# A change to a kernel

A Trainium2 kernel in raw Bass. Each change is traced through the code before it is run; then its result is given, and at the end why.

## The inputs

From the reference program:

~~~python
kernel_name = 'mk_adj_preln_d1_adj_r2_5f6166'
_drawn_inputs = setup_inputs
def setup_inputs(seed: int=0):
    np.random.seed(seed)
    _w = jnp.asarray
    def _rec_inputs():
        import jax
        import jax.numpy as jnp
        _gk = jax.random.key(seed)
        x = 7.22e-05 + 1 * jax.random.normal(jax.random.fold_in(_gk, 1), (64, 128, 1024), jnp.float32)
        _a = jax.random.bernoulli(jax.random.fold_in(_gk, 2), 0.03125, (128, 128))
        _a = jnp.logical_or(_a, jnp.swapaxes(_a, -1, -2))
        _a = jnp.logical_or(_a, jnp.eye(128, dtype=bool))
        _af = _a.astype(jnp.float32)
        _af = _af * jax.random.uniform(jax.random.fold_in(_gk, 3), (128, 128), jnp.float32, 0.05, 0.27663)
        adj = _af
        return (x, adj)
    x, adj = _rec_inputs()
    def _L0_gnn_setup():
        import jax, jax.numpy as jnp
        import numpy as np
        N, B, T = (1024, 16, 128)
        key = jax.random.key(seed)
        k1, k2, k3, k4 = jax.random.split(key, 4)
        x = jax.random.normal(k1, (B, T, N), dtype=jnp.float32)
        weight = jax.random.normal(k2, (T, T), dtype=jnp.float32) * (1.0 / np.sqrt(T))
        bias = jax.random.normal(k3, (T,), dtype=jnp.float32) * 0.01
        u = jax.random.uniform(k4, (N * N, 2), dtype=jnp.float32, minval=1e-06, maxval=1.0 - 1e-06)
        gumbel = -jnp.log(-jnp.log(u))
        return {'x': x, 'weight': weight, 'bias': bias, 'gumbel': gumbel}
    _L0_gnn_all = _L0_gnn_setup()
    _L0_gnn_in = {k: v for k, v in _L0_gnn_all.items() if k in ('bias', 'gumbel')}
    del _L0_gnn_all
    return {'x': x, 'adj': adj, 'L0_gnn_bias': _L0_gnn_in['bias'], 'L0_gnn_gumbel': _L0_gnn_in['gumbel']}
def setup_inputs(seed=0):
    import zlib
    import numpy as np
    out = dict(_drawn_inputs(seed))
    spreads = {}
    factors = {'L0_gnn_bias': 6.683, 'L0_gnn_gumbel': 5.902}
    for name, (base, spread) in spreads.items():
        noise = np.random.default_rng([zlib.crc32(name.encode()), seed]).standard_normal(out[name].shape)
        drawn = base * np.exp(spread * noise) if base else spread * noise
        out[name] = jnp.asarray(drawn.astype(out[name].dtype))
    for name, factor in factors.items():
        out[name] = (out[name] * factor).astype(out[name].dtype)
    return out
~~~

## The kernel

This version passes the check below. Parts that the changes do not touch are left out, as marked.

~~~python
from contextlib import ExitStack
import concourse.bass as bass
from concourse import mybir
ALU = mybir.AluOpType
ACT = mybir.ActivationFunctionType
AX_X = mybir.AxisListType.X
F32 = mybir.dt.float32
F16 = mybir.dt.float16
P = 128
BODY1 = 16
KEPT = (0, 8)
KEEP_AFTER = (4, 15)
POOL_SUMS = (0, 3, 6, 8, 12)
VECTOR_SUMS = (10, 12, 14)
VECTOR_ADD = 8
NORM_GROUPS = ((0, 2), (2, 2), (4, 4), (8, 4), (12, 2), (14, 2))
BODY = 8
RESIDENT = 0
GUMBEL_SLOTS = 7
POOL_MARGINS = 4
EPS = 1e-5
NORM_MIN = 1e-12
TINY = 1e-30
COMMON_SCALE = 0.125
W_SCALE = 1024.0
Y_SCALE = 256.0
A_SCALE = 2.0 ** 14
Q_MIN = 1e-6
def gnn_kernel(nc, x, adj, bias, gumbel, out):
    B, T, N = x.shape
    C = N // P
    H = 512
    TRIPS1, TRIPS = B // BODY1, B // BODY
    NG, HS = len(NORM_GROUPS), 8
    PAIRS = BODY // 2
    HC = C // 2
    NP, NT, NK = len(POOL_SUMS), BODY1 - len(POOL_SUMS), len(KEPT)
    TENSOR_SUMS = tuple(j for j in range(BODY1) if j not in POOL_SUMS)
    assert T == P and N == 2 * H and B % BODY == B % BODY1 == 0 and NK * TRIPS1 == TRIPS and PAIRS % 2 == 0 and RESIDENT == 0
    gumbel_rows = gumbel.rearrange("(c p d) g -> c p (d g)", p=P, d=N)
    bias_col = bias.rearrange("(t o) -> t o", o=1)
    with ExitStack() as ctx:
        def sb(name, shape, dt=F32):
            return ctx.enter_context(nc.sbuf_tensor(name, shape, dt))
        def sem(name):
            return ctx.enter_context(nc.semaphore(name))
        xring = sb("xring", [P, BODY, N])
        hring = sb("hring", [P, 5, N])
        ybuf = sb("ybuf", [P, 7, N])
        zbuf = sb("zbuf", [P, 4, N])
        obuf = sb("obuf", [P, 4, N])
# ... lines 52 to 54 left out
        ident = sb("ident", [P, P])
        ident16 = sb("ident16", [P, P], F16)
        ones = sb("ones", [P, P])
# ... lines 58 to 72 left out
        rstd = sb("rstd", [P, B])
        nbias = sb("nbias", [P, B])
        norm2 = sb("norm2", [P, C])
        rnorm = sb("rnorm", [P, C])
# ... lines 77 to 92 left out
        w_abs = obuf[:, 2, 0:P]
        adjm = xring[:, 0:4, :].bitcast(F16).rearrange("p a (b n) -> p (a b) n", b=2)
        nmask = xring[:, 4:8, :].bitcast(F16).rearrange("p a (b n) -> p (a b) n", b=2)
        S, sq, xn = (hring[:, k, :] for k in (2, 1, 3))
        x1 = ([xring[:, k, :] for k in range(8)] + [ybuf[:, k, :] for k in range(7)] + [obuf[:, 0, :]])
        gum7 = a16[:, :, :, :, :].bitcast(F32).rearrange("p k m c n -> p (k m c n)").rearrange(
            "p (r n) -> p r n", r=GUMBEL_SLOTS)
        gum = [gum7[:, k, :] for k in range(GUMBEL_SLOTS)] + [
            obuf[:, 2:4, :].rearrange("p a n -> p (a n)")]
        g0, g1 = ([g.rearrange("p (d g) -> p g d", g=2)[:, k, :] for g in gum] for k in (0, 1))
        margin = g0
        h1 = [hring[:, k, :] for k in range(4)] + [zbuf[:, k, :] for k in (1, 2, 3)] + [obuf[:, 1, :]]
        acc = zbuf[:, 0, :]
        def tile16(half, mat, k):
            return a16[:, half, mat, 2 * k:2 * k + 2, :].rearrange("p c n -> p (c n)")
        sim_flat = xring[:, 4:8, :].rearrange("p a n -> p (a n)")
        sim_start = [sum(C - 1 - m for m in range(k)) * P for k in range(C)]
        def sim_copy(k, c):
            a = sim_start[k] + (c - k - 1) * P
            return sim_flat[:, a:a + P]
# ... lines 113 to 116 left out
        rows_hi, rows_lo = xring[:, 4:8, :], xring[:, 0:4, :]
        spare = hring[:, 3:5, :].rearrange("p a (b n) -> p (a b) n", b=2)
        side = hring[:, 3, 0:H]
        x_first = {j: obuf[:, j % 4, :] for j in range(1, BODY)}
        z = zbuf[:, :, :].rearrange("p a (b n) -> p (a b) n", b=2)
        y16 = ybuf[:, :, :].bitcast(F16).rearrange("p a n -> p (a n)").rearrange(
            "p (q k u n) -> p q k u n", q=2, k=2, u=7)
# ... lines 124 to 126 left out
        LO, HI = slice(0, H), slice(H, N)
        ps = ctx.enter_context(nc.psum_tensor("ps", [P, 8, H], F32))
        pair = [ps[:, 2 * k:2 * k + 2, :].rearrange("p a n -> p (a n)") for k in range(4)]
        ps_avg = pair[0]
        ps_xw1 = pair[1]
        ps_w = ps[:, 7, :]
        ps_norm = [ps[:, 6 + half, 0:HC] for half in (0, 1)]
        ps_bc = pair[1]
        ps_sim = [pair[2], pair[0], pair[1]]
        ps_sym = [pair[1], pair[3], pair[2], pair[0]]
        ps_com = [pair[1], pair[0]]
        ps_diag = pair[2]
# ... lines 139 to 142 left out
        FIRST_OUT = ((0, LO, ps_a[0]), (1, LO, ps_b[0]), (0, HI, ps_d[0]), (1, HI, ps_a[1]))
# ... lines 144 to 158 left out
        s_pchain = sem("pool_chain")
        s_norm = sem("norms_ready")
        s_h = sem("h_ready")
        s_hpe = sem("h_summed_by_tensor")
        s_hpool = sem("h_summed_by_pool")
        s_xw1 = sem("xw1_ready")
        s_xw1used = sem("xw1_stored")
        s_mine = sem("h_summed_by_vector")
        s_S = sem("S_ready")
        s_sq = sem("sq_ready")
        s_n2 = sem("norm2_ready")
        s_n2s = sem("norm2_in_sbuf")
        s_rn = sem("rnorm_ready")
        s_bc = sem("rnorm_row_ready")
        s_xn = sem("xn_ready")
        s_sim = sem("sim_ready")
        s_simcopy = sem("sim_copied")
        s_margin = sem("margin_ready")
        s_pmargin = sem("margin_by_pool_ready")
        s_adj = sem("adj_ready")
# ... lines 179 to 204 left out
        s_xf = {j: sem(f"x_first_loaded{j}") for j in range(1, BODY)}
        s_first = sem("first_pair_block_read")
        s_fh = sem("first_h_ready")
# ... lines 208 to 223 left out
        def before(i, j):
            return sum(k not in EARLY for k in range(1, j)) if isinstance(i, int) and i == 0 else (
                (BODY - 1) * i + j - 1 - len(EARLY))
        def norm_group(j):
            return [a + n > j for a, n in NORM_GROUPS].index(True)
        GROUPS = ((0, 2), (2, 1), (3, 2), (5, 2))
        A12 = 6
        EARLY = (1, 4, 5)
        FIRST, SECOND = (0, A12, 1, 2), (3, 4, 5, 6)
        @block.sync
        def _(sp):
            for q in s_store:
                sp.sem_inc(q, 16)
            sp.dma_start(w[:], adj).then_inc(s_consts, 16)
            sp.dma_start(x1[0], x[0]).then_inc(s_x1[0], 16)
            sp.dma_start(x1[1], x[1]).then_inc(s_x1[1], 16)
            sp.dma_start(bias_sb[:], bias_col).then_inc(s_bias, 16)
            for j in range(2, BODY1):
                sp.dma_start(x1[j], x[j]).then_inc(s_x1[j], 16)
            def load1(i, j):
                sp.wait_ge(s_h, BODY1 * (i - 1) + j + 1)
                sp.dma_start(x1[j], x[BODY1 * i + j]).then_inc(s_x1[j], 16)
            def load_gumbel(c):
                sp.dma_start(gum[c], gumbel_rows[c]).then_inc(s_gum[c], 16)
            with sp.Fori(1, TRIPS1 - 1) as i:
                for j in range(BODY1):
                    load1(i, j)
            for j in range(BODY1):
                load1(TRIPS1 - 1, j)
            for c in range(C):
                load_gumbel(c)
            sp.wait_ge(s_hpe, NT * (TRIPS1 + 1) - 2)
            sp.dma_start(x_first[1], x[1]).then_inc(s_xf[1], 16)
            sp.wait_ge(s_adj, C)
            for j in range(2, BODY):
                if j == 5:
                    sp.wait_ge(s_fh, 1)
                if j > 5:
                    sp.wait_ge(s_hhi, j - 5)
                sp.dma_start(x_first[j], x[j]).then_inc(s_xf[j], 16)
            sp.wait_ge(s_t, 4)
            for j in (0, 1, 2, 3):
                sp.dma_start(xring[:, j, :], x[j]).then_inc(s_x2[j], 16)
            sp.wait_ge(s_alo, 11)
            for j in (4, 5, 6, 7):
                sp.dma_start(xring[:, j, :], x[j]).then_inc(s_x2[j], 16)
            def store_and_reload(i, j, more):
                sp.wait_ge(s_out, BODY * i + j + 1)
                sp.dma_start(out[BODY * i + j], o[j // 2 % 2][j % 2]).then_inc(s_store[j % 4], 16)
                if more:
                    sp.dma_start(xring[:, j, :], x[BODY * (i + 1) + j]).then_inc(s_x2[j], 16)
            with sp.Fori(0, TRIPS - 1) as i:
                for j in range(BODY):
                    store_and_reload(i, j, True)
            for j in range(BODY - 2):
                store_and_reload(TRIPS - 1, j, False)
            sp.wait_ge(s_end, 1)
            sp.dma_start(out[B - 1][:, HI], o[1][1][:, HI]).then_inc(s_store[3], 16)
            store_and_reload(TRIPS - 1, BODY - 2, False)
            sp.wait_ge(s_end, 2)
            sp.dma_start(out[B - 1][:, LO], o[1][1][:, LO]).then_inc(s_store[3], 16)
            for k, q in enumerate(s_store):
                sp.wait_ge(q, 16 * (B // 4 + (2 if k == 3 else 1)))
        @block.gpsimd
        def _(pool):
            nc.gpsimd.memset(neg_half[:], -0.5).then_inc(s_pchain, 1)
            nc.gpsimd.memset(eps[:], EPS).then_inc(s_pchain, 1)
            nc.gpsimd.memset(minus_one[:], -1.0).then_inc(s_pchain, 1)
            nc.gpsimd.memset(acc, 0.0).then_inc(s_pchain, 1)
            nc.gpsimd.memset(ones[:], 1.0).then_inc(s_pchain, 1)
            nc.gpsimd.memset(neg_quarter[:], -0.25).then_inc(s_pchain, 1)
            pool.wait_ge(s_pchain, 6)
            nc.gpsimd.affine_select(out=ident[:], in_=ones[:], compare_op=ALU.is_equal, fill=0.0, base=0,
                                    pattern=[[-1, P]], channel_multiplier=1).then_inc(s_ident, 1)
            pool.wait_ge(s_ident, 1)
            nc.gpsimd.tensor_copy(ident16[:], ident[:]).then_inc(s_ident, 1)
            def norms(i, g):
                i, g = i + g // NG, g % NG
                a, n = NORM_GROUPS[g]
                done = 6 + 3 * (NG * i + g)
                pool.wait_ge(s_mom, BODY1 * i + a + n)
                nc.gpsimd.tensor_tensor(var_eps[:, 0:n], moments[:, a:a + n, 1], eps[:, 0:n],
                                        ALU.add).then_inc(s_pchain, 1)
                nc.gpsimd.tensor_tensor(neg_mean[:, 0:n], moments[:, a:a + n, 0], minus_one[:, 0:n],
                                        ALU.mult).then_inc(s_pchain, 1)
                pool.wait_ge(s_pchain, done + 2)
                r = rstd[:, bass.ds(BODY1 * i + a, n)]
                nc.gpsimd.tensor_tensor(r, var_eps[:, 0:n], neg_half[:, 0:n], ALU.pow).then_inc(s_pchain, 1)
                pool.wait_ge(s_pchain, done + 3)
                nc.gpsimd.tensor_tensor(nbias[:, bass.ds(BODY1 * i + a, n)], neg_mean[:, 0:n], r,
                                        ALU.mult).then_inc(s_norm, 1)
                pool.wait_ge(s_norm, NG * (i + 1) + g + 1)
            def add(i, j):
                k = POOL_SUMS.index(j)
                pool.wait_ge(s_h, BODY1 * i + j + 1)
                pool.wait_ge(s_hpool, NP * (i + 1) + k)
                nc.gpsimd.tensor_tensor(acc, acc, h1[j % HS], ALU.add).then_inc(s_hpool, 1)
            pool.sem_inc(s_hpool, NP)
            pool.sem_inc(s_norm, NG)
            def sums(i):
                for g, (a, n) in enumerate(NORM_GROUPS):
                    norms(i, g + 1)
                    for j in range(a, a + n):
                        if j in POOL_SUMS:
                            add(i, j)
            norms(0, 0)
            pool.wait_ge(s_wchain, 5)
            nc.gpsimd.tensor_copy(w16[:, 0, :], w_inv[:]).then_inc(s_w16, 1)
            pool.wait_ge(s_w16, 1)
            nc.gpsimd.tensor_tensor(w16[:, 1, :], w_inv[:], w16[:, 0, :], ALU.subtract).then_inc(s_w16, 1)
            with pool.Fori(0, TRIPS1 - 1) as i:
                sums(i)
            last = TRIPS1 - 1
            norms(last, 1)
            add(last, 0)
            norms(last, 2)
            add(last, 3)
            norms(last, 3)
            norms(last, 4)
            norms(last, 5)
            add(last, 6)
            for half in (0, 1):
                cols = slice(half * HC, (half + 1) * HC)
                pool.wait_ge(s_n2s, half + 1)
                nc.gpsimd.tensor_tensor(rnorm[:, cols], norm2[:, cols], neg_half[:, cols], ALU.pow).then_inc(s_rn, 1)
            for c in range(C - POOL_MARGINS, C):
                pool.wait_ge(s_gum[c], 16)
                nc.gpsimd.tensor_tensor(margin[c], g1[c], g0[c], ALU.subtract).then_inc(s_pmargin, 1)
            def z_sums(r):
                pool.wait_ge(s_z, 2 * r + 2)
# ... lines 354 to 373 left out
        def _(act):
            def relu1(i, j):
                act.wait_ge(s_norm, NG * (i + 1) + norm_group(j) + 1)
                last = (j + BODY1 - HS) % BODY1
                trip = i + 1 if j >= HS else i
                if last in POOL_SUMS:
                    act.wait_ge(s_hpool, NP * trip + POOL_SUMS.index(last) + 1)
                else:
                    act.wait_ge(s_hpe, NT * trip + TENSOR_SUMS.index(last) + 1)
                t = BODY1 * i + j
                nc.scalar.activation(h1[j % HS], x1[j], ACT.Relu, bias=nbias[:, bass.ds(t, 1)],
                                     scale=rstd[:, bass.ds(t, 1)]).then_inc(s_h, 1)
            def keep(n):
                act.wait_ge(s_xw1, n + 1)
                nc.scalar.activation(xw_res[:, bass.ds(n, 1), :].rearrange("p a n -> p (a n)"),
                                     ps_xw1, ACT.Copy).then_inc(s_xw1used, 1)
            act.wait_ge(s_wchain, 5)
            nc.scalar.activation(w_unit[:], w_inv[:], ACT.Copy).then_inc(s_w, 1)
            act.sem_inc(s_xw1used, 1)
            act.sem_inc(s_v, 3)
            def relus(i, except_for=()):
                for j in range(BODY1):
                    if j not in except_for:
                        relu1(i, j)
                    if j in KEEP_AFTER and not (except_for and j == KEEP_AFTER[-1]):
                        keep(NK * i + KEEP_AFTER.index(j))
            with act.Fori(0, TRIPS1 - 1) as i:
                relus(i)
            relus(TRIPS1 - 1, VECTOR_SUMS)
            for half, m in enumerate((LO, HI)):
                act.wait_ge(s_S, half + 1)
                nc.scalar.activation(sq[:, m], S[:, m], ACT.Square, scale=1.0 / B).then_inc(s_sq, 1)
            keep(NK * TRIPS1 - 1)
            def relu2_wide(i, q, b):
                i, q = i + q // PAIRS, q % PAIRS
                j = 2 * q + b
                n = (BODY - 1) * i + j - 1
                first = isinstance(i, int) and i == 0 and j in x_first
                src = x_first[j] if first else xring[:, j, :]
                if first:
                    act.wait_ge(s_xf[j], 16)
                else:
                    act.wait_ge(s_x2[j], 16 * (i + 1))
                act.wait_ge(s_hlo, before(i, j) + 1)
                back = (3 if q == 1 else 2) if b == 0 else (1 if q == 0 else 2)
                act.wait_ge(s_xw2, n + 3 - back)
                t = BODY * i + j
                nc.scalar.activation(h32, src, ACT.Relu, bias=nbias[:, bass.ds(t, 1)],
                                     scale=rstd[:, bass.ds(t, 1)]).then_inc(s_h32, 1)
# ... lines 423 to 434 left out
            def z_of(i, q, b):
                i, q = i + q // PAIRS, q % PAIRS
                j, r = 2 * q + b, PAIRS * i + q
                if b == 0:
                    act.wait_ge(s_y, 4 * r + 4)
                if isinstance(i, int) and i == 0 and j == EARLY[1]:
                    src = xw_res[:, 0:1, :].rearrange("p a (m n) -> p (a m) n", m=2)
                elif j == RESIDENT:
                    src = xw_res[:, bass.ds(i, 1), :].rearrange("p a (m n) -> p (a m) n", m=2)
                else:
                    act.wait_ge(s_xw2, (BODY - 1) * i + j + 2)
                    src = ps_xw2.rearrange("p (m n) -> p m n", m=2)
                dst = z[:, 1:3, :] if b == 0 else z[:, 0:4:3, :]
                nc.scalar.activation(dst, src, ACT.Copy, scale=Y_SCALE / W_SCALE).then_inc(s_z, 1)
            def y_high_first(u):
                act.wait_ge(s_z, 2 if u >= 2 else 1)
                nc.scalar.activation(y16[:, 0, 0, u, :], z[:, (u + 1) % 4, :], ACT.Copy).then_inc(s_yhi, 1)
# ... lines 452 to 480 left out
            def act_pair(i, q, ahead1, ahead2):
                partial(i, q, 0)
                if ahead1:
                    z_of(i, q + 1, 0)
                    y_high(i, q + 1, 0)
                partial(i, q, 1)
                if ahead2:
                    relu2(i, q + 2, 0)
                partial(i, q, 2)
                if ahead1:
                    z_of(i, q + 1, 1)
                    y_high(i, q + 1, 1)
                if ahead2:
                    relu2(i, q + 2, 1)
                if ahead1:
                    y_high(i, q + 1, 2)
                    y_high(i, q + 1, 3)
            def copied(c):
                act.wait_ge(s_com, c + 1)
                nc.scalar.activation(count16[c][:, (c + 1) * P:], ps_com[c % 2][:, (c + 1) * P:],
                                     ACT.Copy).then_inc(s_copy, 1)
            z_of(0, 0, 0)
            def relu_first(j):
                act.wait_ge(s_xf[j], 16)
                if j > 1:
                    act.wait_ge(s_xw2, j)
                nc.scalar.activation(first_h[j], x_first[j], ACT.Relu, bias=nbias[:, j:j + 1],
                                     scale=rstd[:, j:j + 1]).then_inc(s_fh, 1)
            relu_first(1)
            y_high_first(0)
            y_high_first(1)
            for c in range(C - 1):
                act.wait_ge(s_sim, c + 1)
                a = sim_start[c]
                nc.scalar.activation(sim_flat[:, a:a + (C - 1 - c) * P], ps_sim[c % 3][:, (c + 1) * P:],
                                     ACT.Copy).then_inc(s_simcopy, 1)
            z_of(0, 0, 1)
            y_high_first(2)
# ... lines 519 to 548 left out
            def high(mat, src):
                nc.scalar.activation(a16[:, 0, mat, :, :], src, ACT.Copy).then_inc(s_ahi, 1)
# ... lines 551 to 599 left out
                act_pair(TRIPS - 1, q, q + 1 < PAIRS, q + 2 < PAIRS)
        @block.tensor
        def _(pe):
            pe.sem_inc(s_hpe, NT)
            pe.sem_inc(s_mm, 14)
            pe.sem_inc(s_xw2, 2)
            pe.wait_ge(s_wabs, 1)
# ... lines 607 to 610 left out
            for m in range(2):
                nc.tensor.matmul(ps_avg[:, m * H:m * H + P], zeros[:], ones[:], start=True, stop=True,
                                 skip_group_check=True)
            def stay_awake(dst, n, start=True):
                for _ in range(n):
                    nc.tensor.matmul(dst, zeros[:], ones[:], start=start, stop=True, skip_group_check=True)
            def bcast(dst, col, half):
                for c in range(half * HC, (half + 1) * HC):
                    mm = nc.tensor.matmul(dst[:, c * P:(c + 1) * P], col[:, c:c + 1].broadcast_to([P, P]), ident[:],
                                          start=True, stop=True, skip_group_check=True)
                return mm
            pe.wait_ge(s_w, 1)
            def kept(i, j):
                h = h1[j % HS]
                pe.wait_ge(s_h, BODY1 * i + j + 1)
                pe.wait_ge(s_xw1used, NK * i + KEPT.index(j) + 1)
                for c in range(C):
                    mm = nc.tensor.matmul(ps_xw1[:, c * P:(c + 1) * P], h[:, c * P:(c + 1) * P], w_unit[:],
                                          start=True, stop=True, skip_group_check=True)
                mm.then_inc(s_xw1, 1)
            def sums(i, except_for=()):
                for j in range(BODY1):
                    h = h1[j % HS]
                    skipped = sum(v < j for v in except_for)
                    if j in KEPT and not (except_for and j == KEPT[-1]):
                        kept(i, j)
                    if j in TENSOR_SUMS and j not in except_for:
                        pe.wait_ge(s_h, BODY1 * i + j + 1 - skipped)
                        for m in (LO, HI):
                            mm = nc.tensor.matmul(ps_avg[:, m], ident[:], h[:, m], start=False, stop=True,
                                                  skip_group_check=True)
                        mm.then_inc(s_hpe, 1)
            with pe.Fori(0, TRIPS1 - 1) as i:
                sums(i)
            sums(TRIPS1 - 1, VECTOR_SUMS)
            kept(TRIPS1 - 1, KEPT[-1])
            stay_awake(ps[:, 5, 0:P], 3)
            for half in (0, 1):
                pe.wait_ge(s_sq, half + 1)
                for k in range(HC):
                    c = half * HC + k
                    mm = nc.tensor.matmul(ps_norm[half][:, k:k + 1], sq[:, c * P:(c + 1) * P], ones[:, 0:1],
                                          start=True, stop=True, skip_group_check=True)
                mm.then_inc(s_n2, 1)
            stay_awake(ps[:, 5, 0:P], 7)
            pe.wait_ge(s_xw1used, NK * TRIPS1 + 1)
            for half in (0, 1):
                pe.wait_ge(s_rn, half + 1)
                bcast(ps_bc, rnorm, half).then_inc(s_bc, 1)
            def first_xw(j, chunks):
                pe.wait_ge(s_fh, EARLY.index(j) + 1)
                for c in chunks:
                    mm = nc.tensor.matmul(ps_xw2[:, c * P:(c + 1) * P], first_h[j][:, c * P:(c + 1) * P], w_unit[:],
                                          start=True, stop=True, skip_group_check=True)
                return mm
            for c in range(C):
                if c >= 3:
                    pe.wait_ge(s_adj, c - 2)
                for m in range(2):
                    if c == 0:
                        pe.wait_ge(s_xn, m + 1)
                    a, b = max(c * P, m * H), (m + 1) * H
                    if a < b:
                        mm = nc.tensor.matmul(ps_sim[c % 3][:, a:b], xn[:, c * P:(c + 1) * P], xn[:, a:b],
                                              start=True, stop=True, skip_group_check=True)
                if 1 <= c < 5:
                    last_xw = first_xw(1, (2 * c - 2, 2 * c - 1))
                    if c == 4:
                        last_xw.then_inc(s_xw2, 1)
                if c >= 1:
                    pe.wait_ge(s_simcopy, c)
                for k in range(c):
                    mm = nc.tensor.transpose(ps_sim[c % 3][:, k * P:(k + 1) * P], sim_copy(k, c), ident[:])
                mm.then_inc(s_sim, 1)
            def sym_start(c):
                if c % 2 == 0:
                    for m in (LO, HI):
                        nc.tensor.matmul(ps_sym[c % 4][:, m], ident16[:], adjm[:, c, m], start=True, stop=False,
                                         skip_group_check=True)
                nc.tensor.matmul(ps_sym[c % 4][:, c * P:(c + 1) * P], ident16[:], ident16[:],
                                 start=(c % 2 == 1), stop=False, skip_group_check=True)
# ... lines 692 to 827 left out
                def made(mat):
                    pe.wait_ge(s_alo, 9 + SECOND.index(mat))
# ... lines 830 to 882 left out
        def _(dve):
# ... lines 884 to 912 left out
            with dve.Fori(1, TRIPS1) as i:
                for q in range(BODY1 // 2):
                    stats_of(i, q)
            def margin_of(c):
                dve.wait_ge(s_gum[c], 16)
                nc.vector.tensor_tensor(margin[c], g1[c], g0[c], ALU.subtract).then_inc(s_margin, 1)
            mine = h1[VECTOR_SUMS[0] % HS]
            not_tensor = sum(j in TENSOR_SUMS for j in VECTOR_SUMS)
            dve.wait_ge(s_hpe, NT * TRIPS1 + TENSOR_SUMS.index(VECTOR_SUMS[0] - HS) + 1)
            done = 0
            for n, j in enumerate(VECTOR_SUMS):
                t = B - BODY1 + j
                dve.wait_ge(s_norm, NG * TRIPS1 + norm_group(j) + 1)
                nc.vector.tensor_scalar(x1[j], x1[j], rstd[:, t:t + 1], nbias[:, t:t + 1], ALU.mult,
                                        ALU.add).then_inc(s_mine, 1)
                done += 1
                dve.wait_ge(s_mine, done)
                if n == 0:
                    nc.vector.tensor_scalar(mine, x1[j], 0.0, None, ALU.max).then_inc(s_mine, 1)
                else:
                    nc.vector.scalar_tensor_tensor(out=mine, in0=x1[j], scalar=0.0, in1=mine, op0=ALU.max,
                                                   op1=ALU.add).then_inc(s_mine, 1)
                done += 1
                dve.wait_ge(s_mine, done)
                if n == 0:
                    dve.wait_ge(s_h, BODY1 * (TRIPS1 - 1) + VECTOR_ADD + 1)
                    nc.vector.tensor_tensor(mine, mine, h1[VECTOR_ADD % HS], ALU.add).then_inc(s_mine, 1)
                    done += 1
                    dve.wait_ge(s_mine, done)
                elif n == 1:
                    dve.wait_ge(s_hpool, NP * TRIPS1 + POOL_SUMS.index(6) + 1)
                    nc.vector.tensor_tensor(mine, mine, acc, ALU.add).then_inc(s_mine, 1)
                    done += 1
                    dve.wait_ge(s_mine, done)
            dve.wait_ge(s_hpe, NT * (TRIPS1 + 1) - not_tensor)
            for m in (LO, HI):
                nc.vector.tensor_tensor(S[:, m], ps_avg[:, m], mine[:, m], ALU.add).then_inc(s_S, 1)
            for half in (0, 1):
                margin_of(half)
                dve.wait_ge(s_n2, half + 1)
                nc.vector.tensor_scalar(norm2[:, half * HC:(half + 1) * HC], ps_norm[half], NORM_MIN ** 2, None,
                                        ALU.max).then_inc(s_n2s, 1)
            margin_of(2)
            def y_low_first(u):
                dve.wait_ge(s_yhi, u + 1)
                nc.vector.tensor_tensor(y16[:, 0, 1, u, :], z[:, (u + 1) % 4, :], y16[:, 0, 0, u, :],
                                        ALU.subtract).then_inc(s_y, 1)
            for half, m in enumerate((LO, HI)):
                dve.wait_ge(s_bc, half + 1)
                dve.wait_ge(s_S, half + 1)
                nc.vector.scalar_tensor_tensor(out=xn[:, m], in0=S[:, m], scalar=1.0 / B, in1=ps_bc[:, m],
                                               op0=ALU.mult, op1=ALU.mult).then_inc(s_xn, 1)
            margin_of(3)
            for c in range(C):
                dve.wait_ge(s_sim, c + 1)
                if c < C - 1:
                    dve.wait_ge(s_simcopy, c + 1)
                if c < C - POOL_MARGINS:
                    dve.wait_ge(s_margin, c + 1)
                else:
                    dve.wait_ge(s_pmargin, c + POOL_MARGINS - C + 1)
                nc.vector.tensor_tensor(adjm[:, c, :], ps_sim[c % 3], margin[c], ALU.is_gt).then_inc(s_adj, 1)
                if c in (1, 3):
                    y_low_first(c // 2)
            dve.wait_ge(s_adj, C)
            for c in range(1, C, 2):
                dve.wait_ge(s_sym, c + 1)
# ... lines 980 to 1094 left out
            def rooted_two(rows, k, half, part):
                rooted(rows, k, half, 2 * part)
                rooted(rows, k, half, 2 * part + 1)
# ... lines 1098 to 1217 left out
_INS = ["x", "adj", "L0_gnn_bias", "L0_gnn_gumbel"]
_OUTS = [((64, 128, 1024), "float32")]
def kernel(**inputs):
# ... lines 1221 to 1226 left out
    for name in _INS:
        a = _np.ascontiguousarray(inputs[name])
        arrays[f"in_{name}_dram"] = a
        args.append(nc.dram_tensor(f"in_{name}_dram", a.shape, _mybir.dt.from_np(a.dtype), kind="ExternalInput").ap())
    for i, (shape, dtype) in enumerate(_OUTS):
        dt = _mybir.dt.from_np(_np.dtype(dtype))
        args.append(nc.dram_tensor(f"out_{i}_dram", shape, dt, kind="ExternalOutput").ap())
# ... lines 1234 to 1238 left out
~~~

## The check

Each version is built for the chip and then run in the instruction-level simulator with its race detector on. The run must end, and the outputs must be finite and agree with the reference within bounds. A version can fail by a data race, a semaphore race, a deadlock, NaN or inf, wrong values, a read of memory that it has not written, or a refusal by the build. The simulator fills memory that was never written with NaN and refuses most reads of bytes that still belong to an earlier tile. The race detector takes semaphore waits and drains, with what follows from them, as order. Queue order serves between TensorE's matmuls and transposes, except in the row-tile case below; on another engine it does not order a compute instruction's write after an earlier compute instruction's read, whatever the distance. It also counts as data races, when nothing orders them, two engines on one PSUM bank and 32-partition quadrant, reads included; two matmuls from different row tiles of one tiling mode into one bank and quadrant; and two Pool instructions in which different Q7 cores both read or both write the same 16 partitions, the cores being counted from each operand's start partition. A wait on an engine's compute instruction covers its earlier compute instructions. Most reads of SBUF or PSUM bytes last written under another tensor's name are refused, padding included.

## Change 1, to the kernel above

~~~diff
--- before.py
+++ after.py
@@ -10,14 +10,11 @@
 BODY1 = 16
 KEPT = (0, 8)
 KEEP_AFTER = (4, 15)
-POOL_SUMS = (0, 3, 6, 8, 12)
-VECTOR_SUMS = (10, 12, 14)
-VECTOR_ADD = 8
-NORM_GROUPS = ((0, 2), (2, 2), (4, 4), (8, 4), (12, 2), (14, 2))
+NORM_GROUPS = tuple((j, 2) for j in range(0, BODY1, 2))
 BODY = 8
 RESIDENT = 0
 GUMBEL_SLOTS = 7
-POOL_MARGINS = 4
+POOL_MARGINS = 6
 EPS = 1e-5
 NORM_MIN = 1e-12
 TINY = 1e-30
@@ -34,8 +31,7 @@
     NG, HS = len(NORM_GROUPS), 8
     PAIRS = BODY // 2
     HC = C // 2
-    NP, NT, NK = len(POOL_SUMS), BODY1 - len(POOL_SUMS), len(KEPT)
-    TENSOR_SUMS = tuple(j for j in range(BODY1) if j not in POOL_SUMS)
+    NK, QC = len(KEPT), 2
     assert T == P and N == 2 * H and B % BODY == B % BODY1 == 0 and NK * TRIPS1 == TRIPS and PAIRS % 2 == 0 and RESIDENT == 0
     gumbel_rows = gumbel.rearrange("(c p d) g -> c p (d g)", p=P, d=N)
     bias_col = bias.rearrange("(t o) -> t o", o=1)
@@ -93,7 +89,8 @@
         w_abs = obuf[:, 2, 0:P]
         adjm = xring[:, 0:4, :].bitcast(F16).rearrange("p a (b n) -> p (a b) n", b=2)
         nmask = xring[:, 4:8, :].bitcast(F16).rearrange("p a (b n) -> p (a b) n", b=2)
-        S, sq, xn = (hring[:, k, :] for k in (2, 1, 3))
+        xnT, ST, xn = (hring[:, k, :] for k in (2, 1, 3))
+        sq = zbuf[:, 2, :]
         x1 = ([xring[:, k, :] for k in range(8)] + [ybuf[:, k, :] for k in range(7)] + [obuf[:, 0, :]])
         gum7 = a16[:, :, :, :, :].bitcast(F32).rearrange("p k m c n -> p (k m c n)").rearrange(
             "p (r n) -> p r n", r=GUMBEL_SLOTS)
@@ -102,7 +99,6 @@
         g0, g1 = ([g.rearrange("p (d g) -> p g d", g=2)[:, k, :] for g in gum] for k in (0, 1))
         margin = g0
         h1 = [hring[:, k, :] for k in range(4)] + [zbuf[:, k, :] for k in (1, 2, 3)] + [obuf[:, 1, :]]
-        acc = zbuf[:, 0, :]
         def tile16(half, mat, k):
             return a16[:, half, mat, 2 * k:2 * k + 2, :].rearrange("p c n -> p (c n)")
         sim_flat = xring[:, 4:8, :].rearrange("p a n -> p (a n)")
@@ -117,7 +113,8 @@
         rows_hi, rows_lo = xring[:, 4:8, :], xring[:, 0:4, :]
         spare = hring[:, 3:5, :].rearrange("p a (b n) -> p (a b) n", b=2)
         side = hring[:, 3, 0:H]
-        x_first = {j: obuf[:, j % 4, :] for j in range(1, BODY)}
+        x_first = {j: obuf[:, j % 4, :] for j in range(2, BODY)}
+        x_first[1] = zbuf[:, 0, :]
         z = zbuf[:, :, :].rearrange("p a (b n) -> p (a b) n", b=2)
         y16 = ybuf[:, :, :].bitcast(F16).rearrange("p a n -> p (a n)").rearrange(
             "p (q k u n) -> p q k u n", q=2, k=2, u=7)
@@ -130,9 +127,9 @@
         ps_avg = pair[0]
         ps_xw1 = pair[1]
         ps_w = ps[:, 7, :]
-        ps_norm = [ps[:, 6 + half, 0:HC] for half in (0, 1)]
-        ps_bc = pair[1]
-        ps_sim = [pair[2], pair[0], pair[1]]
+        ps_back = [pair[1 - g // 2][:, g % 2 * H:g % 2 * H + QC * P] for g in range(C // QC)]
+        ps_sim = [pair[k] for k in (2, 3, 1, 0, 2, 1, 0, 2)]
+        SIM_FREE = {4: 1, 5: 3, 6: 4, 7: 5}
         ps_sym = [pair[1], pair[3], pair[2], pair[0]]
         ps_com = [pair[1], pair[0]]
         ps_diag = pair[2]
@@ -160,16 +157,14 @@
         s_norm = sem("norms_ready")
         s_h = sem("h_ready")
         s_hpe = sem("h_summed_by_tensor")
-        s_hpool = sem("h_summed_by_pool")
         s_xw1 = sem("xw1_ready")
         s_xw1used = sem("xw1_stored")
-        s_mine = sem("h_summed_by_vector")
-        s_S = sem("S_ready")
-        s_sq = sem("sq_ready")
         s_n2 = sem("norm2_ready")
         s_n2s = sem("norm2_in_sbuf")
         s_rn = sem("rnorm_ready")
-        s_bc = sem("rnorm_row_ready")
+        s_ST = sem("S_turned_in_sbuf")
+        s_xnT = sem("xn_turned_ready")
+        s_back = sem("xn_turned_back")
         s_xn = sem("xn_ready")
         s_sim = sem("sim_ready")
         s_simcopy = sem("sim_copied")
@@ -250,10 +245,9 @@
                     load1(i, j)
             for j in range(BODY1):
                 load1(TRIPS1 - 1, j)
+            sp.dma_start(x_first[1], x[1]).then_inc(s_xf[1], 16)
             for c in range(C):
                 load_gumbel(c)
-            sp.wait_ge(s_hpe, NT * (TRIPS1 + 1) - 2)
-            sp.dma_start(x_first[1], x[1]).then_inc(s_xf[1], 16)
             sp.wait_ge(s_adj, C)
             for j in range(2, BODY):
                 if j == 5:
@@ -289,18 +283,16 @@
             nc.gpsimd.memset(neg_half[:], -0.5).then_inc(s_pchain, 1)
             nc.gpsimd.memset(eps[:], EPS).then_inc(s_pchain, 1)
             nc.gpsimd.memset(minus_one[:], -1.0).then_inc(s_pchain, 1)
-            nc.gpsimd.memset(acc, 0.0).then_inc(s_pchain, 1)
             nc.gpsimd.memset(ones[:], 1.0).then_inc(s_pchain, 1)
             nc.gpsimd.memset(neg_quarter[:], -0.25).then_inc(s_pchain, 1)
-            pool.wait_ge(s_pchain, 6)
+            pool.wait_ge(s_pchain, 5)
             nc.gpsimd.affine_select(out=ident[:], in_=ones[:], compare_op=ALU.is_equal, fill=0.0, base=0,
                                     pattern=[[-1, P]], channel_multiplier=1).then_inc(s_ident, 1)
             pool.wait_ge(s_ident, 1)
             nc.gpsimd.tensor_copy(ident16[:], ident[:]).then_inc(s_ident, 1)
             def norms(i, g):
-                i, g = i + g // NG, g % NG
                 a, n = NORM_GROUPS[g]
-                done = 6 + 3 * (NG * i + g)
+                done = 5 + 3 * (NG * i + g)
                 pool.wait_ge(s_mom, BODY1 * i + a + n)
                 nc.gpsimd.tensor_tensor(var_eps[:, 0:n], moments[:, a:a + n, 1], eps[:, 0:n],
                                         ALU.add).then_inc(s_pchain, 1)
@@ -313,38 +305,20 @@
                 nc.gpsimd.tensor_tensor(nbias[:, bass.ds(BODY1 * i + a, n)], neg_mean[:, 0:n], r,
                                         ALU.mult).then_inc(s_norm, 1)
                 pool.wait_ge(s_norm, NG * (i + 1) + g + 1)
-            def add(i, j):
-                k = POOL_SUMS.index(j)
-                pool.wait_ge(s_h, BODY1 * i + j + 1)
-                pool.wait_ge(s_hpool, NP * (i + 1) + k)
-                nc.gpsimd.tensor_tensor(acc, acc, h1[j % HS], ALU.add).then_inc(s_hpool, 1)
-            pool.sem_inc(s_hpool, NP)
             pool.sem_inc(s_norm, NG)
-            def sums(i):
-                for g, (a, n) in enumerate(NORM_GROUPS):
-                    norms(i, g + 1)
-                    for j in range(a, a + n):
-                        if j in POOL_SUMS:
-                            add(i, j)
             norms(0, 0)
             pool.wait_ge(s_wchain, 5)
             nc.gpsimd.tensor_copy(w16[:, 0, :], w_inv[:]).then_inc(s_w16, 1)
             pool.wait_ge(s_w16, 1)
             nc.gpsimd.tensor_tensor(w16[:, 1, :], w_inv[:], w16[:, 0, :], ALU.subtract).then_inc(s_w16, 1)
-            with pool.Fori(0, TRIPS1 - 1) as i:
-                sums(i)
-            last = TRIPS1 - 1
-            norms(last, 1)
-            add(last, 0)
-            norms(last, 2)
-            add(last, 3)
-            norms(last, 3)
-            norms(last, 4)
-            norms(last, 5)
-            add(last, 6)
-            for half in (0, 1):
-                cols = slice(half * HC, (half + 1) * HC)
-                pool.wait_ge(s_n2s, half + 1)
+            for g in range(1, NG):
+                norms(0, g)
+            with pool.Fori(1, TRIPS1) as i:
+                for g in range(NG):
+                    norms(i, g)
+            for g in range(C // QC):
+                cols = slice(g * QC, (g + 1) * QC)
+                pool.wait_ge(s_n2s, g + 1)
                 nc.gpsimd.tensor_tensor(rnorm[:, cols], norm2[:, cols], neg_half[:, cols], ALU.pow).then_inc(s_rn, 1)
             for c in range(C - POOL_MARGINS, C):
                 pool.wait_ge(s_gum[c], 16)
@@ -376,10 +350,7 @@
                 act.wait_ge(s_norm, NG * (i + 1) + norm_group(j) + 1)
                 last = (j + BODY1 - HS) % BODY1
                 trip = i + 1 if j >= HS else i
-                if last in POOL_SUMS:
-                    act.wait_ge(s_hpool, NP * trip + POOL_SUMS.index(last) + 1)
-                else:
-                    act.wait_ge(s_hpe, NT * trip + TENSOR_SUMS.index(last) + 1)
+                act.wait_ge(s_hpe, BODY1 * trip + last + 1)
                 t = BODY1 * i + j
                 nc.scalar.activation(h1[j % HS], x1[j], ACT.Relu, bias=nbias[:, bass.ds(t, 1)],
                                      scale=rstd[:, bass.ds(t, 1)]).then_inc(s_h, 1)
@@ -391,19 +362,11 @@
             nc.scalar.activation(w_unit[:], w_inv[:], ACT.Copy).then_inc(s_w, 1)
             act.sem_inc(s_xw1used, 1)
             act.sem_inc(s_v, 3)
-            def relus(i, except_for=()):
+            with act.Fori(0, TRIPS1) as i:
                 for j in range(BODY1):
-                    if j not in except_for:
-                        relu1(i, j)
-                    if j in KEEP_AFTER and not (except_for and j == KEEP_AFTER[-1]):
+                    relu1(i, j)
+                    if j in KEEP_AFTER:
                         keep(NK * i + KEEP_AFTER.index(j))
-            with act.Fori(0, TRIPS1 - 1) as i:
-                relus(i)
-            relus(TRIPS1 - 1, VECTOR_SUMS)
-            for half, m in enumerate((LO, HI)):
-                act.wait_ge(s_S, half + 1)
-                nc.scalar.activation(sq[:, m], S[:, m], ACT.Square, scale=1.0 / B).then_inc(s_sq, 1)
-            keep(NK * TRIPS1 - 1)
             def relu2_wide(i, q, b):
                 i, q = i + q // PAIRS, q % PAIRS
                 j = 2 * q + b
@@ -499,20 +462,32 @@
                 act.wait_ge(s_com, c + 1)
                 nc.scalar.activation(count16[c][:, (c + 1) * P:], ps_com[c % 2][:, (c + 1) * P:],
                                      ACT.Copy).then_inc(s_copy, 1)
-            z_of(0, 0, 0)
             def relu_first(j):
                 act.wait_ge(s_xf[j], 16)
                 if j > 1:
                     act.wait_ge(s_xw2, j)
+                else:
+                    act.wait_ge(s_hpe, BODY1 * TRIPS1 + HS + 1)
                 nc.scalar.activation(first_h[j], x_first[j], ACT.Relu, bias=nbias[:, j:j + 1],
                                      scale=rstd[:, j:j + 1]).then_inc(s_fh, 1)
+            act.wait_ge(s_hpe, BODY1 * (TRIPS1 + 1))
+            for g in range(C // QC):
+                m = slice(g * QC * P, (g + 1) * QC * P)
+                nc.scalar.activation(ST[:, m], ps_avg[:, m], ACT.Copy).then_inc(s_ST, 1)
             relu_first(1)
-            y_high_first(0)
-            y_high_first(1)
+            for g in range(C // QC):
+                m = slice(g * QC * P, (g + 1) * QC * P)
+                act.wait_ge(s_back, g + 1)
+                nc.scalar.activation(xn[:, m], ps_back[g], ACT.Copy).then_inc(s_xn, 1)
+            act.wait_ge(s_fh, 1)
             for c in range(C - 1):
+                if c == 1:
+                    z_of(0, 0, 0)
+                elif c in (2, 3):
+                    y_high_first(c - 2)
                 act.wait_ge(s_sim, c + 1)
                 a = sim_start[c]
-                nc.scalar.activation(sim_flat[:, a:a + (C - 1 - c) * P], ps_sim[c % 3][:, (c + 1) * P:],
+                nc.scalar.activation(sim_flat[:, a:a + (C - 1 - c) * P], ps_sim[c][:, (c + 1) * P:],
                                      ACT.Copy).then_inc(s_simcopy, 1)
             z_of(0, 0, 1)
             y_high_first(2)
@@ -600,7 +575,7 @@
                 act_pair(TRIPS - 1, q, q + 1 < PAIRS, q + 2 < PAIRS)
         @block.tensor
         def _(pe):
-            pe.sem_inc(s_hpe, NT)
+            pe.sem_inc(s_hpe, BODY1)
             pe.sem_inc(s_mm, 14)
             pe.sem_inc(s_xw2, 2)
             pe.wait_ge(s_wabs, 1)
@@ -614,11 +589,6 @@
             def stay_awake(dst, n, start=True):
                 for _ in range(n):
                     nc.tensor.matmul(dst, zeros[:], ones[:], start=start, stop=True, skip_group_check=True)
-            def bcast(dst, col, half):
-                for c in range(half * HC, (half + 1) * HC):
-                    mm = nc.tensor.matmul(dst[:, c * P:(c + 1) * P], col[:, c:c + 1].broadcast_to([P, P]), ident[:],
-                                          start=True, stop=True, skip_group_check=True)
-                return mm
             pe.wait_ge(s_w, 1)
             def kept(i, j):
                 h = h1[j % HS]
@@ -628,59 +598,58 @@
                     mm = nc.tensor.matmul(ps_xw1[:, c * P:(c + 1) * P], h[:, c * P:(c + 1) * P], w_unit[:],
                                           start=True, stop=True, skip_group_check=True)
                 mm.then_inc(s_xw1, 1)
-            def sums(i, except_for=()):
+            with pe.Fori(0, TRIPS1) as i:
                 for j in range(BODY1):
                     h = h1[j % HS]
-                    skipped = sum(v < j for v in except_for)
-                    if j in KEPT and not (except_for and j == KEPT[-1]):
+                    if j in KEPT:
                         kept(i, j)
-                    if j in TENSOR_SUMS and j not in except_for:
-                        pe.wait_ge(s_h, BODY1 * i + j + 1 - skipped)
-                        for m in (LO, HI):
-                            mm = nc.tensor.matmul(ps_avg[:, m], ident[:], h[:, m], start=False, stop=True,
-                                                  skip_group_check=True)
-                        mm.then_inc(s_hpe, 1)
-            with pe.Fori(0, TRIPS1 - 1) as i:
-                sums(i)
-            sums(TRIPS1 - 1, VECTOR_SUMS)
-            kept(TRIPS1 - 1, KEPT[-1])
-            stay_awake(ps[:, 5, 0:P], 3)
-            for half in (0, 1):
-                pe.wait_ge(s_sq, half + 1)
-                for k in range(HC):
-                    c = half * HC + k
-                    mm = nc.tensor.matmul(ps_norm[half][:, k:k + 1], sq[:, c * P:(c + 1) * P], ones[:, 0:1],
-                                          start=True, stop=True, skip_group_check=True)
-                mm.then_inc(s_n2, 1)
-            stay_awake(ps[:, 5, 0:P], 7)
+                    pe.wait_ge(s_h, BODY1 * i + j + 1)
+                    for c in range(C):
+                        mm = nc.tensor.matmul(ps_avg[:, c * P:(c + 1) * P], h[:, c * P:(c + 1) * P], ident[:],
+                                              start=False, stop=True, is_transpose=True, skip_group_check=True)
+                    mm.then_inc(s_hpe, 1)
+            stay_awake(ps[:, 5, 0:P], 6)
             pe.wait_ge(s_xw1used, NK * TRIPS1 + 1)
-            for half in (0, 1):
-                pe.wait_ge(s_rn, half + 1)
-                bcast(ps_bc, rnorm, half).then_inc(s_bc, 1)
+            for g in range(C // QC):
+                pe.wait_ge(s_xnT, g + 1)
+                for k in range(QC):
+                    c = g * QC + k
+                    mm = nc.tensor.transpose(ps_back[g][:, k * P:(k + 1) * P], xnT[:, c * P:(c + 1) * P], ident[:])
+                mm.then_inc(s_back, 1)
             def first_xw(j, chunks):
                 pe.wait_ge(s_fh, EARLY.index(j) + 1)
                 for c in chunks:
                     mm = nc.tensor.matmul(ps_xw2[:, c * P:(c + 1) * P], first_h[j][:, c * P:(c + 1) * P], w_unit[:],
                                           start=True, stop=True, skip_group_check=True)
                 return mm
-            for c in range(C):
-                if c >= 3:
-                    pe.wait_ge(s_adj, c - 2)
+            def sim_part(c, a, b):
+                return nc.tensor.matmul(ps_sim[c][:, a:b], xn[:, c * P:(c + 1) * P], xn[:, a:b], start=True, stop=True,
+                                        skip_group_check=True)
+            def sim_direct(c):
+                if c in SIM_FREE:
+                    pe.wait_ge(s_adj, SIM_FREE[c])
                 for m in range(2):
-                    if c == 0:
-                        pe.wait_ge(s_xn, m + 1)
                     a, b = max(c * P, m * H), (m + 1) * H
                     if a < b:
-                        mm = nc.tensor.matmul(ps_sim[c % 3][:, a:b], xn[:, c * P:(c + 1) * P], xn[:, a:b],
-                                              start=True, stop=True, skip_group_check=True)
-                if 1 <= c < 5:
-                    last_xw = first_xw(1, (2 * c - 2, 2 * c - 1))
-                    if c == 4:
+                        sim_part(c, a, b)
+            for g in range(C // QC):
+                pe.wait_ge(s_xn, g + 1)
+                a, b = g * QC * P, (g + 1) * QC * P
+                mm = sim_part(0, a, b)
+                if g == C // QC - 1:
+                    mm.then_inc(s_sim, 1)
+                sim_part(1, max(a, P), b)
+            for c in range(1, C):
+                if c + 1 < C:
+                    sim_direct(c + 1)
+                if 3 <= c < 7:
+                    pe.wait_ge(s_adj, 2)
+                    last_xw = first_xw(1, (2 * c - 6, 2 * c - 5))
+                    if c == 6:
                         last_xw.then_inc(s_xw2, 1)
-                if c >= 1:
-                    pe.wait_ge(s_simcopy, c)
+                pe.wait_ge(s_simcopy, c)
                 for k in range(c):
-                    mm = nc.tensor.transpose(ps_sim[c % 3][:, k * P:(k + 1) * P], sim_copy(k, c), ident[:])
+                    mm = nc.tensor.transpose(ps_sim[c][:, k * P:(k + 1) * P], sim_copy(k, c), ident[:])
                 mm.then_inc(s_sim, 1)
             def sym_start(c):
                 if c % 2 == 0:
@@ -916,53 +885,29 @@
             def margin_of(c):
                 dve.wait_ge(s_gum[c], 16)
                 nc.vector.tensor_tensor(margin[c], g1[c], g0[c], ALU.subtract).then_inc(s_margin, 1)
-            mine = h1[VECTOR_SUMS[0] % HS]
-            not_tensor = sum(j in TENSOR_SUMS for j in VECTOR_SUMS)
-            dve.wait_ge(s_hpe, NT * TRIPS1 + TENSOR_SUMS.index(VECTOR_SUMS[0] - HS) + 1)
-            done = 0
-            for n, j in enumerate(VECTOR_SUMS):
-                t = B - BODY1 + j
-                dve.wait_ge(s_norm, NG * TRIPS1 + norm_group(j) + 1)
-                nc.vector.tensor_scalar(x1[j], x1[j], rstd[:, t:t + 1], nbias[:, t:t + 1], ALU.mult,
-                                        ALU.add).then_inc(s_mine, 1)
-                done += 1
-                dve.wait_ge(s_mine, done)
-                if n == 0:
-                    nc.vector.tensor_scalar(mine, x1[j], 0.0, None, ALU.max).then_inc(s_mine, 1)
-                else:
-                    nc.vector.scalar_tensor_tensor(out=mine, in0=x1[j], scalar=0.0, in1=mine, op0=ALU.max,
-                                                   op1=ALU.add).then_inc(s_mine, 1)
-                done += 1
-                dve.wait_ge(s_mine, done)
-                if n == 0:
-                    dve.wait_ge(s_h, BODY1 * (TRIPS1 - 1) + VECTOR_ADD + 1)
-                    nc.vector.tensor_tensor(mine, mine, h1[VECTOR_ADD % HS], ALU.add).then_inc(s_mine, 1)
-                    done += 1
-                    dve.wait_ge(s_mine, done)
-                elif n == 1:
-                    dve.wait_ge(s_hpool, NP * TRIPS1 + POOL_SUMS.index(6) + 1)
-                    nc.vector.tensor_tensor(mine, mine, acc, ALU.add).then_inc(s_mine, 1)
-                    done += 1
-                    dve.wait_ge(s_mine, done)
-            dve.wait_ge(s_hpe, NT * (TRIPS1 + 1) - not_tensor)
-            for m in (LO, HI):
-                nc.vector.tensor_tensor(S[:, m], ps_avg[:, m], mine[:, m], ALU.add).then_inc(s_S, 1)
-            for half in (0, 1):
-                margin_of(half)
-                dve.wait_ge(s_n2, half + 1)
-                nc.vector.tensor_scalar(norm2[:, half * HC:(half + 1) * HC], ps_norm[half], NORM_MIN ** 2, None,
-                                        ALU.max).then_inc(s_n2s, 1)
-            margin_of(2)
+            for c in range(C - POOL_MARGINS):
+                margin_of(c)
+            for g in range(C // QC):
+                dve.wait_ge(s_ST, g + 1)
+                for c in range(g * QC, (g + 1) * QC):
+                    m = slice(c * P, (c + 1) * P)
+                    nc.vector.scalar_tensor_tensor(out=sq[:, m], in0=ST[:, m], scalar=1.0 / B ** 2, in1=ST[:, m],
+                                                   op0=ALU.mult, op1=ALU.mult,
+                                                   accum_out=norm2[:, c:c + 1]).then_inc(s_n2, 1)
+                dve.wait_ge(s_n2, (g + 1) * QC)
+                cols = slice(g * QC, (g + 1) * QC)
+                nc.vector.tensor_scalar(norm2[:, cols], norm2[:, cols], NORM_MIN ** 2, None, ALU.max).then_inc(s_n2s, 1)
             def y_low_first(u):
                 dve.wait_ge(s_yhi, u + 1)
                 nc.vector.tensor_tensor(y16[:, 0, 1, u, :], z[:, (u + 1) % 4, :], y16[:, 0, 0, u, :],
                                         ALU.subtract).then_inc(s_y, 1)
-            for half, m in enumerate((LO, HI)):
-                dve.wait_ge(s_bc, half + 1)
-                dve.wait_ge(s_S, half + 1)
-                nc.vector.scalar_tensor_tensor(out=xn[:, m], in0=S[:, m], scalar=1.0 / B, in1=ps_bc[:, m],
-                                               op0=ALU.mult, op1=ALU.mult).then_inc(s_xn, 1)
-            margin_of(3)
+            for g in range(C // QC):
+                dve.wait_ge(s_rn, g + 1)
+                m = slice(g * QC * P, (g + 1) * QC * P)
+                by_chunk = rnorm[:, g * QC:(g + 1) * QC].rearrange("p (c o) -> p c o", o=1).broadcast_to([P, QC, P])
+                nc.vector.scalar_tensor_tensor(out=xnT[:, m].rearrange("p (c n) -> p c n", c=QC),
+                                               in0=ST[:, m].rearrange("p (c n) -> p c n", c=QC), scalar=1.0 / B,
+                                               in1=by_chunk, op0=ALU.mult, op1=ALU.mult).then_inc(s_xnT, 1)
             for c in range(C):
                 dve.wait_ge(s_sim, c + 1)
                 if c < C - 1:
@@ -971,9 +916,9 @@
                     dve.wait_ge(s_margin, c + 1)
                 else:
                     dve.wait_ge(s_pmargin, c + POOL_MARGINS - C + 1)
-                nc.vector.tensor_tensor(adjm[:, c, :], ps_sim[c % 3], margin[c], ALU.is_gt).then_inc(s_adj, 1)
-                if c in (1, 3):
-                    y_low_first(c // 2)
+                nc.vector.tensor_tensor(adjm[:, c, :], ps_sim[c], margin[c], ALU.is_gt).then_inc(s_adj, 1)
+                if c in (3, 5):
+                    y_low_first(c // 2 - 1)
             dve.wait_ge(s_adj, C)
             for c in range(1, C, 2):
                 dve.wait_ge(s_sym, c + 1)
~~~

### Trace

1. The diff, in order.
   - Constants: Pool and Vector sums go, NORM_GROUPS becomes eight pairs, POOL_MARGINS becomes 6.
   - Names: xnT, ST, xn = hring 2, 1, 3. sq = zbuf[2]. acc (zbuf[0]) goes and x_first[1] moves to zbuf[0].
   - PSUM: ps_norm and ps_bc go, ps_back comes, and ps_sim becomes pairs 2,3,1,0,2,1,0,2 with SIM_FREE.
   - Semaphores: s_hpool, s_mine, s_S, s_sq and s_bc go. s_ST, s_xnT and s_back come.
   - SP: x[1] is loaded earlier, without the s_hpe wait.
   - Pool: five memsets, plain norms loop, rnorm in four groups.
   - ACT: all relus in one loop, then ST copies, relu_first(1) and xn copies. z_of and y_high_first move into the sim loop.
   - PE: sums become fp32 transposes accumulating into ps_avg. Turned-back transposes and a new sim order follow.
   - DVE: norms by `accum_out`, xnT, moved y_low_first.

2. Pool counts. The five memsets bring s_pchain to 5. norms(0,0) has done=5 and waits for 7, then 8. norms(1,0) has done=5+24=29, after 8 groups of 3. The last, (3,7), has done=5+93=98 and waits for 101. var_eps is rewritten only after `pool.wait_ge(s_norm, NG * (i + 1) + g + 1)`, which covers the multiply that follows the pow. norm_group(j) gives j//2, and ACT waits for 8(i+1)+j//2+1, matching the preset of 8. stats_of and any later s_pchain use are left out.

3. Is an h1 slot overwritten too early? relu1 waits for `BODY1 * trip + last + 1`. At i=0, j=0 it wants 9, and the preset is 16. At i=0, j=8 it wants 17: sum 0 done, the previous reader of h1[0]. At i=1, j=0 it wants 25: sum 8 of trip 0. At i=3, j=15 it wants 72: sum 7 of trip 3. kept reads h before the counted transpose on the same queue, and matmuls complete in program order. keep after j=4 and j=15 feeds kept(i,8) and kept(i+1,0), so s_xw1used advances 1,2,3 to 9 and no cycle forms.

4. Do the transposes really accumulate? `start=False, is_transpose=True`, h and ident in F32, output F32. The opening zero matmuls start at columns 0 and H of banks 0 and 1. Under the Trainium skill's PSUM page, a start clears the bits of the whole bank and then sets those of the written columns. Columns 0:128 thus hold 0 and add, and the other columns are overwritten first and added to later. That page says that transposes of 1- or 2-byte elements never accumulate, while an fp32 transpose sets the bit. It does not state outright that fp32 transposes add on trn2, though its contrast points that way. The operand order (data stationary, identity moving) gives h chunk transposed. This remains a residual risk, not a shown fault.

5. ST and norms. ACT waits for s_hpe ≥ 80 = 16+64, so every sum is finished and hring[1] and ps_avg are free to use. ST copy g reads columns 256g:256g+256. DVE squares: ST·(1/B²)·ST, summed along free t, one partition per node, into norm2[:, c]. s_n2 reaches 2,4,6,8 before each in-place max. Both tensor inputs start at partition 0. sq writes zbuf[2] (h1[5]), freed through s_ST and ACT's wait for 80. The Trainium skill describes an accumulator output as a main instruction plus an accumulator read; whether the builder sums for these two ops is not printed, and sum is what the name implies.

6. rnorm and xnT. Pool waits for s_n2s g+1, raises two columns to -0.5, increments s_rn. DVE waits for s_rn g+1. by_chunk is [P,2,1] broadcast to [P,2,128], matching in0 and out. The result, ST/B·rnorm, is the former xn turned. xnT is hring[2], whose last h1 reader is covered by 80.

7. Does ps_back collide with readers? g=0 and 1 use banks 2 and 3, which held xw1: PE waits for s_xw1used ≥ 9, all eight stores. g=2 uses bank 0, read by ST copies 0 and 1. s_xnT ≥ 3 follows from s_rn ≥ 3, s_n2s ≥ 3 and s_ST ≥ 3, so both are finished. g=3 uses bank 1, read by ST copies 2 and 3, and s_xnT ≥ 4 implies s_ST ≥ 4. ACT reads ps_back[g] only after s_back g+1, while PE writes another bank. Stay_awake stays on bank 5. All ordered.

8. zbuf[0] as x_first[1]. No printed earlier writer remains, so the unguarded DMA has nobody to overtake. relu_first(1) waits for s_xf[1]. z_of(0,0,0) later writes zbuf[0] upper half and zbuf[1] lower half, after `act.wait_ge(s_fh, 1)`, which completes that read. first_h is left out. The wait for 73 means sum 8 of trip 3, the last reader of h1[0], and 80 was already waited for. x_first[5] in obuf[1] now follows only h1[7], also long finished.

9. Sim banks.
   - c=0 and c=1 are built piecewise on pairs 2 and 3 as s_xn reaches 1..4. s_sim becomes 1 at the last piece of c=0.
   - c=2 (pair 1) and c=3 (pair 0) follow s_xn ≥ 4, so ACT's ps_back reads are done.
   - c=4 on pair 2 waits for adj ≥ 1, c=5 on pair 1 for adj ≥ 3 (c=2), c=6 on pair 0 for adj ≥ 4 (c=3), c=7 on pair 2 for adj ≥ 5 (c=4).
   - Each adj op itself waits for the ACT copy, so both readers are covered.
   - first_xw waits for adj ≥ 2, which frees pair 3. ps_xw2's own definition is left out, but it fits pair 3.

10. Can the sim chain stall? At c=1 PE wants simcopy 1, which ACT gives after s_sim 1. At c=3 it wants adj 1 and 2, which need sim 2 and simcopy 2, both earlier. At c=6 it wants adj 5 for sim 7: adj 5 needs sim 5 and simcopy 5, given after c=4. DVE stops at c=3 for s_yhi ≥ 1, given by ACT before its c=2 copy, and at c=5 for s_yhi 2, given before c=3. z_of(0,0,0) wants s_y ≥ 4, which held in the old order before any y_low_first, so it is preset. z_of(0,0,1) wants s_xw2 3 = preset 2 plus the increment at c=6. No cycle.

11. Margins: DVE does 0 and 1, Pool 2..7. At c=2 DVE waits for s_pmargin ≥ 1, at c=7 for 6. Counts agree.

12. What follows sim? sym uses pairs 1,3,2,0. Formerly pair 2 was last held by c=6 and pair 0 by c=7; now pair 0 by c=6 and pair 2 by c=7. If an early sym_start(2) relied on adj ≥ 7, it would race. sym rows need adjacency columns from every row block, which suggests adj 8 before then, but the deciding waits are left out and no fault is shown.

13. Weighing: every printed handoff closes. The riskiest new access is the turned-back transpose into banks 0 and 1 over ps_avg, closed by `pe.wait_ge(s_xnT, g + 1)` through s_ST. Remaining doubts are accumulation by fp32 transposes and the unseen sym waits over pair 2. The forecast is a pass.

Verdict before the run: it passes the check (chance of passing: 74 in 100).

### Result

The version passed the check. It also gave the right result on a Trainium2 chip.

## Why change 1 passed

A near version failed with a data race:

~~~text
PsumBankConflict: PSUM bank conflict (core 0): Activation READ(ps) and the earlier PE WRITE(ps) both use PSUM bank 2, partitions 0-31, and nothing orders them: the earlier instruction is PE instruction #590 and engine Activation is only synchronized with PE instructions through #588.
Prior Instruction I-2023 :  PE Matmult out=[dt.float32@ps_set+1408:[[4096, 128], [1, 128]]] in=[dt.float32@ident_set:[[128, 128], [1, 128]], dt.float32@hring_set+2432:[[5120, 128], [1, 128]]] start_tensor_calc=True stop_tensor_calc=True is_transpose=True tile_size=(128, 128) tile_position=(0, 0)  update:S[xn_turned_back]++1
[cut]
~~~

From that version to this one:

~~~diff
--- before.py
+++ after.py
@@ -128,5 +128,5 @@
         ps_xw1 = pair[1]
         ps_w = ps[:, 7, :]
-        ps_back = pair[1]
+        ps_back = [pair[1 - g // 2][:, g % 2 * H:g % 2 * H + QC * P] for g in range(C // QC)]
         ps_sim = [pair[k] for k in (2, 3, 1, 0, 2, 1, 0, 2)]
         SIM_FREE = {4: 1, 5: 3, 6: 4, 7: 5}
@@ -479,5 +479,5 @@
                 m = slice(g * QC * P, (g + 1) * QC * P)
                 act.wait_ge(s_back, g + 1)
-                nc.scalar.activation(xn[:, m], ps_back[:, m], ACT.Copy).then_inc(s_xn, 1)
+                nc.scalar.activation(xn[:, m], ps_back[g], ACT.Copy).then_inc(s_xn, 1)
             act.wait_ge(s_fh, 1)
             for c in range(C - 1):
@@ -613,6 +613,7 @@
             for g in range(C // QC):
                 pe.wait_ge(s_xnT, g + 1)
-                for c in range(g * QC, (g + 1) * QC):
-                    mm = nc.tensor.transpose(ps_back[:, c * P:(c + 1) * P], xnT[:, c * P:(c + 1) * P], ident[:])
+                for k in range(QC):
+                    c = g * QC + k
+                    mm = nc.tensor.transpose(ps_back[g][:, k * P:(k + 1) * P], xnT[:, c * P:(c + 1) * P], ident[:])
                 mm.then_inc(s_back, 1)
             def first_xw(j, chunks):
~~~

The place where this could most easily break is the turning back of `xnT` through PSUM. PE writes group g+1 while ACT still copies group g into `xn`, and the only tie between them is `act.wait_ge(s_back, g + 1)`, which covers group g alone.

The passing version keeps the two apart by bank: `ps_back = [pair[1 - g // 2][:, g % 2 * H:g % 2 * H + QC * P] for g in range(C // QC)]` gives groups 0 to 3 the banks 2, 3, 0 and 1.

The near version had `ps_back = pair[1]`. There columns 0 to 511 are bank 2, so groups 0 and 1 shared bank 2 and groups 2 and 3 shared bank 3. Its message names a PE transpose into element 1408 of `ps`, which is bank 2, column 384, chunk 3, the end of group 1. ACT is synchronised only two PE instructions back, at the end of group 0, so its read is likely the copy of group 0.

The deciding rule is the check's, and the PSUM skill page states it too: two engines on one bank and 32-partition quadrant need an order, even at disjoint columns.

Moving to banks 0 and 1 reuses `ps_avg`. `pe.wait_ge(s_xnT, g + 1)` closes that, since `s_xnT` follows from `s_rn`, `s_n2s` and `s_ST`.

The trace in hindsight. The forecast was right. Step 7 decided it: it gave each group its own bank, tied banks 0 and 1 to the finished `ST` copies, and noted "while PE writes another bank", which is exactly what the near version lacked.



Step 4 left open whether an fp32 transpose with `start=False` adds; the right result in the simulator and on the chip settles that it does here. Step 5's guess that `accum_out` sums is settled likewise. Step 12 rested on left-out `sym` waits over pair 2; the check found no race there. Step 8 rested on the left-out `first_h`, step 9 on the left-out `ps_xw2`, and step 10 inferred the preset of `s_y`.

To carry over. When PE fills PSUM in groups while another engine drains the previous group, map each group to its 2 KiB bank and check that a group in flight never shares a bank with the one being read, disjoint columns notwithstanding. When that moves groups onto reused banks, follow the semaphore chain back to the banks' last readers.
